# A change to a kernel

A Trainium2 kernel in raw Bass. Each change is traced through the code before it is run; then its result is given, and at the end why.

## The inputs

From the reference program:

~~~python
kernel_name = 'mk_xattn_ffn_d1_seqx_r4_a66b46'
~~~

The reference program's inputs, by name, type and shape:

~~~text
x: float32 [2, 1024, 256]
ctx_1024: float32 [2, 154, 256]
L0_xattn_proj_q: float32 [16, 256, 64]
L0_xattn_bias_q: float32 [1, 16, 1, 64]
L0_xattn_proj_k: float32 [16, 256, 64]
L0_xattn_bias_k: float32 [1, 16, 1, 64]
L0_xattn_proj_v: float32 [16, 256, 64]
L0_xattn_bias_v: float32 [1, 16, 1, 64]
L0_xattn_w_out: float32 [256, 1024]
L0_ffn_w_gate: float32 [704, 256]
L0_ffn_w_up: float32 [704, 256]
L0_ffn_w_down: float32 [256, 704]
~~~

## The kernel

This version passes the check below. Parts that the changes do not touch are left out, as marked.

~~~python
from contextlib import ExitStack
import numpy as np
import concourse.bass as bass
from concourse import mybir
ALU = mybir.AluOpType
ACT = mybir.ActivationFunctionType
AX = mybir.AxisListType
F32 = mybir.dt.float32
F16 = mybir.dt.float16
I32 = mybir.dt.int32
P = 128
B, N, D = 2, 1024, 256
L = 154
H, DK = 16, 64
F = 704
BLOCK = 16
EPS = 1e-5
KC = D // P
STEPS = N // P
PAIRS = H // 2
PW = 2 * L
QUADS = PAIRS // 2
QW = 2 * PW
SC = H * L
CHUNKS = -(-SC // P)
SCP = CHUNKS * P
GROUPS = CHUNKS // 4
W1 = 2 * F
W1T = W1 // P
GU = F // 2
FC = -(-F // P)
FP_ = FC * P
WALL = W1T * D + KC * F
WSLICE = WALL // STEPS
WS = 16.0
VWS = 1.0 / 16.0
VW_SCALE = WS * WS * VWS
LOGIT = 1.0 / (WS * WS * DK ** 0.5)
# ... lines 39 to 44 stand in the diff
def exists(i):
    return not isinstance(i, int) or 0 <= i < STEPS
def wait(eng, sem, value):
# ... lines 48 to 57 stand in the diff
        def sb(name, shape, dt):
            return ctx.enter_context(nc.sbuf_tensor(name, shape, dt))
        def sem(name):
            return ctx.enter_context(nc.semaphore(name))
        xs = sb("xs", [P, B, STEPS, D], F32)
        wq_h = sb("wq_h", [P, KC, H * DK], F16)
        wq_l = sb("wq_l", [P, KC, H * DK], F16)
        kbd_h = sb("kbd_h", [P, B, PAIRS, PW], F16)
        kbd_l = sb("kbd_l", [P, B, PAIRS, PW], F16)
        vw = sb("vw", [P, B, CHUNKS, 2 * D], F16)
        wot_h = sb("wot_h", [P, PAIRS, D], F16)
        wot_l = sb("wot_l", [P, PAIRS, D], F16)
        wffn = sb("wffn", [P, WALL], F32)
# ... lines 71 to 83 left out
        RAW = H * KC * DK
        arena = sb("arena", [P, 6 * RAW], F32)
# ... lines 86 to 93 left out
        pT = arena[:, PT0:PT0 + GROUPS * 512].bitcast(F16).rearrange("p (a g n) -> p a g n", a=2, g=GROUPS)
        QT0 = PT0 + GROUPS * 512
        assert QT0 + 2 * WSLICE <= 6 * RAW
        wtmp = [arena[:, QT0 + j * WSLICE:QT0 + (j + 1) * WSLICE] for j in range(2)]
        wtmp.append(sb("wtmp2", [P, WSLICE], F32)[:, :])
        arena2 = sb("arena2", [P, 4 * B * SCP], F16)
# ... lines 100 to 103 left out
        def take(n):
            cursor[0] += n
            assert cursor[0] <= 2 * B * SCP
            return a2[:, cursor[0] - n:cursor[0]]
        w1_h, w1_l = (take(KC * W1 // 2).bitcast(F16).rearrange("p (c n) -> p c n", c=KC) for _ in range(2))
        wdT = take(FC * D).bitcast(F16).rearrange("p (c n) -> p c n", c=FC)
# ... lines 110 to 120 stand in the diff
        x_tmp = tuple(arena[:, RAW + 3 * F + j * D:RAW + 3 * F + (j + 1) * D] for j in range(3))
        ps = ctx.enter_context(nc.psum_tensor("ps", [P, 8, 512], F32))
        T_BANK, O_BANK, Q_BANK = 4, 6, 7
        HT_BANK, XT_BANK, D_BANK = 4, 6, 7
        RING = 6
        ld_ctx, ld_k, ld_v, ld_o = sem("ld_ctx"), sem("ld_k"), sem("ld_v"), sem("ld_o")
        ld_x, ld_q, ld_ffn, ld_bias = sem("ld_x"), sem("ld_q"), sem("ld_ffn"), sem("ld_bias")
        ident_zero, ident_ready = sem("ident_zero"), sem("ident_ready")
        kbd_zero, vbd_zero, pad_zero = sem("kbd_zero"), sem("vbd_zero"), sem("pad_zero")
        bias_ready = sem("bias_ready")
        w_high, w_low = sem("w_high"), sem("w_low")
        job_mm, job_high, job_low = sem("job_mm"), sem("job_high"), sem("job_low")
        stats_done, ln_step, root = sem("stats_done"), sem("ln_step"), sem("root")
        xn_ready, xt_mm, xt_high, xt_low = sem("xn_ready"), sem("xt_mm"), sem("xt_high"), sem("xt_low")
        q_mm, q_high, q_low = sem("q_mm"), sem("q_high"), sem("q_low")
# ... lines 136 to 150 stand in the diff
        J_K = J_CTX + KC
        J_WO = J_K + PAIRS
        J_V = J_WO + PAIRS // 2
        J_VW = J_V + PAIRS
        J_END = J_VW + B * CHUNKS // 2
        WT_JOBS = [("w1", c, j) for c in range(KC) for j in range(0, W1T, 4)] + \
                  [("wd", 0, j) for j in range(0, FC, 2)]
        def bank(n):
# ... lines 159 to 164 stand in the diff
        wd_tiles = wffn[:, W1T * D:WALL].rearrange("p (r f) -> p r f", r=KC)
        block = ctx.enter_context(nc.Block())
        @block.sync
        def _(sp):
            sp.dma_start(ctx_rows, ctx_in.rearrange("b (s p) d -> p (b s) d", p=L // 2)).then_inc(ld_ctx, 16)
# ... lines 170 to 184 left out
            sp.dma_start(w_tiles[0:rest, full], w_gate[full * P:F, :]).then_inc(ld_ffn, 16)
            sp.dma_start(w_tiles[rest:P, full], w_up[0:P - rest, :]).then_inc(ld_ffn, 16)
            sp.dma_start(w_tiles[:, full + 1:], w_up[P - rest:F, :].rearrange("(j p) d -> p j d", p=P)).then_inc(ld_ffn, 16)
            sp.dma_start(wd_tiles, w_down.rearrange("(r p) f -> p r f", p=P)).then_inc(ld_ffn, 16)
            def store(i):
                for s in range(B):
                    wait(sp, y_ready, 2 * i + s + 1)
                    sp.dma_start(out[s, bass.ds(i * P, P), :], y[:, s, :]).then_inc(stored[s], 16)
            with sp.Fori(0, STEPS) as i:
                store(i)
            for s in range(B):
                sp.wait_ge(stored[s], 16 * STEPS)
        @block.tensor
        def _(pe):
            def three(o, a_h, a_l, b_h, b_l, start, stop):
                pe.matmul(o, a_h, b_h, start=start, stop=False)
                pe.matmul(o, a_h, b_l, start=False, stop=False)
                return pe.matmul(o, a_l, b_h, start=False, stop=stop)
            def free(n):
                wait(pe, job_low, n - RING + 1)
# ... lines 205 to 239 left out
            pe.wait_ge(job_low, J_VW)
# ... lines 241 to 252 left out
            def turn_x(i):
                pe.wait_ge(xn_ready, i + 1)
                wait(pe, q_low, QUADS * i)
                v = xn[:, :, :].rearrange("p s (d c) -> p s c d", c=KC)
                for c in range(KC):
                    for s in range(B):
                        last = pe.transpose(ps[:, Q_BANK, (2 * c + s) * P:(2 * c + s + 1) * P], v[:, s, c], ident[:, :])
                last.then_inc(xt_mm, 1)
            def query(i, j):
                if j == 0:
                    pe.wait_ge(xt_low, i + 1)
                else:
                    pe.wait_ge(q_low, QUADS * i + j)
# ... lines 266 to 271 left out
            def score(i, s, j):
                n = QUADS * (2 * i + s) + j
                if s == 0:
                    pe.wait_ge(q_low, QUADS * i + j + 1)
                wait(pe, exp_done, n - 1)
                for k in range(2):
                    p = 2 * j + k
                    last = three(ps[:, 2 * (j % 2) + k, 0:PW], q_h[:, p, s * P:(s + 1) * P], q_l[:, p, s * P:(s + 1) * P],
                                 kbd_h[:, s, p], kbd_l[:, s, p], True, True)
                last.then_inc(scored, 1)
            def turn_p(i, s, g):
                pe.wait_ge(normed, QUADS * (2 * i + s) + last_quad(g) + 1)
                wait(pe, pt_low, GROUPS * (2 * i + s) + g - 1)
                for k in range(4):
                    last = pe.transpose(ps[:, T_BANK + (s + g) % 2, k * P:(k + 1) * P],
                                        prob[:, s, g * 512 + k * P:g * 512 + (k + 1) * P], ident[:, :])
                last.then_inc(pt_mm, 1)
            def mix(i, s, g):
                if g == 0:
                    wait(pe, x1_ready, 2 * i + s)
# ... lines 292 to 326 stand in the diff
                query(0, j)
            pe.wait_ge(job_low, J_END)
# ... lines 329 to 334 stand in the diff
                wait(pe, wt_low, n - 3)
                o = ps[:, n % 4, :]
                if kind == "w1":
                    for k in range(min(4, W1T - j0)):
                        last = pe.transpose(o[:, k * P:(k + 1) * P], w_tiles[:, j0 + k, c * P:(c + 1) * P], ident[:, :])
                else:
                    for k in range(2):
                        m = min(P, F - (j0 + k) * P)
                        for r in range(KC):
                            last = pe.transpose(o[0:m, k * D + r * P:k * D + (r + 1) * P],
                                                wd_tiles[:, r, (j0 + k) * P:(j0 + k) * P + m], ident[:, :])
                last.then_inc(wt_mm, 1)
            def turn_xq(i, s):
                t = 2 * i + s
                pe.wait_ge(xq_done, t + 1)
                wait(pe, xqt_low, t)
                for c in range(KC):
                    last = pe.transpose(ps[:, XT_BANK, c * P:(c + 1) * P], xq[:, s, c * P:(c + 1) * P], ident[:, :])
                last.then_inc(xqt_mm, 1)
            def gate_up(i, s):
                t = 2 * i + s
                pe.wait_ge(xqt_low, t + 1)
                wait(pe, hid_ready, t)
                for m in range(4):
                    for c in range(KC):
                        last = three(ps[:, m, 0:GU], xnT_h[:, c, 0:P], xnT_l[:, c, 0:P],
                                     w1_h[:, c, m * GU:(m + 1) * GU], w1_l[:, c, m * GU:(m + 1) * GU],
                                     c == 0, c == KC - 1)
                last.then_inc(gu_mm, 1)
            def turn_h(i, s):
                t = 2 * i + s
                pe.wait_ge(hq_done, t + 1)
                wait(pe, ht_low, t)
                for c in range(FC):
                    last = pe.transpose(ps[:, HT_BANK + c // 4, (c % 4) * P:(c % 4 + 1) * P],
                                        hq[:, c * P:(c + 1) * P], ident[:, :])
                last.then_inc(ht_mm, 1)
            def down(i, s):
                t = 2 * i + s
# ... lines 374 to 397 stand in the diff
                act.wait_ge(ld, 16)
                v = raw[name].rearrange("p (h c k) -> p c h k", c=KC, k=DK)
                for c in range(KC):
                    last = act.activation(high[:, c].rearrange("p (h k) -> p h k", h=H), v[:, c], ACT.Copy, scale=WS)
# ... lines 402 to 418 left out
            for j in range(PAIRS // 2):
                act.wait_ge(job_mm, J_WO + j + 1)
                act.activation(wot_h[:, 2 * j:2 * j + 2].rearrange("p a d -> p (a d)"), bank(J_WO + j),
                               ACT.Copy, scale=WS).then_inc(job_high, 1)
# ... lines 423 to 429 left out
            for n in range(J_VW, J_END):
                c = 2 * ((n - J_VW) % (CHUNKS // 2))
                act.wait_ge(job_mm, n + 1)
                act.activation(vw[:, (n - J_VW) // (CHUNKS // 2), c:c + 2, 0:D],
                               bank(n).rearrange("p (k d) -> p k d", k=2), ACT.Copy, scale=VWS).then_inc(job_high, 1)
            def x_high(i):
                act.wait_ge(xt_mm, i + 1)
                act.activation(xnT_h[:, :, :].rearrange("p c t -> p (c t)"), ps[:, Q_BANK, :], ACT.Copy).then_inc(xt_high, 1)
            def q_high_part(i, j):
                act.wait_ge(q_mm, QUADS * i + j + 1)
                for k in range(2):
                    last = act.activation(q_h[:, 2 * j + k], ps[:, Q_BANK, k * 256:(k + 1) * 256], ACT.Identity,
                                          bias=biasT[:, 2 * j + k:2 * j + k + 1])
                last.then_inc(q_high, 1)
            def exps(i, s, j):
                act.wait_ge(ebias_ready, QUADS * (2 * i + s) + j + 1)
                for k in range(4):
                    h = 4 * j + k
                    last = act.activation(prob[:, s, h * L:(h + 1) * L],
                                          ps[:, 2 * (j % 2) + k // 2, (k % 2) * L:(k % 2 + 1) * L],
                                          ACT.Exp, bias=ebias[:, s, h:h + 1], scale=LOGIT,
                                          accum_out=rsum[:, s, h:h + 1])
                last.then_inc(exp_done, 1)
            def p_high(i, s, g):
                t = 2 * i + s
                act.wait_ge(pt_mm, GROUPS * t + g + 1)
                wait(act, mixed, GROUPS * (t - 1) + g + 1)
                act.activation(pT[:, 0, g, :], ps[:, T_BANK + (s + g) % 2, :], ACT.Copy).then_inc(pt_high, 1)
            def attention(i):
# ... lines 459 to 481 stand in the diff
            act.wait_ge(pad_zero, 1)
            for j in range(QUADS):
                exps(0, 0, j)
            steps(act, attention)
# ... lines 486 to 488 left out
            for n, (kind, c, j0) in enumerate(WT_JOBS):
                act.wait_ge(wt_mm, n + 1)
                o = ps[:, n % 4, :]
                if kind == "w1":
                    w = min(4, W1T - j0) * P
                    act.activation(w1_h[:, c, j0 * P:j0 * P + w], o[:, 0:w], ACT.Copy, scale=FS).then_inc(wt_high, 1)
# ... lines 495 to 499 left out
            def xq_high(i, s):
                act.wait_ge(xqt_mm, 2 * i + s + 1)
                act.activation(xnT_h[:, :, 0:P], ps[:, XT_BANK, 0:D].rearrange("p (c t) -> p c t", c=KC),
                               ACT.Copy).then_inc(xqt_high, 1)
            def silu_gate(i, s):
                act.wait_ge(gu_mm, 2 * i + s + 1)
                act.activation(silu.rearrange("p (m n) -> p m n", m=2), ps[:, 0:2, 0:GU], ACT.Silu,
                               scale=1.0 / FS).then_inc(silu_done, 1)
            def h_high(i, s):
                act.wait_ge(ht_mm, 2 * i + s + 1)
                act.activation(hT_h, ps[:, HT_BANK:HT_BANK + 2, :].rearrange("p a n -> p (a n)")[:, 0:FP_],
# ... lines 511 to 524 stand in the diff
                dve.wait_ge(ld, 16)
                dve.wait_ge(w_high, n)
                v = raw[name].rearrange("p (h c k) -> p c h k", c=KC, k=DK)
                for c in range(KC):
                    last = dve.scalar_tensor_tensor(low[:, c].rearrange("p (h k) -> p h k", h=H), v[:, c], WS,
                                                    high[:, c].rearrange("p (h k) -> p h k", h=H),
                                                    ALU.mult, ALU.subtract)
                last.then_inc(w_low, 1)
            dve.wait_ge(job_mm, J_BIAS + 1)
            dve.tensor_scalar(biasT[:, :], bank(J_BIAS)[:, 0:3 * PAIRS], WS, None, ALU.mult).then_inc(bias_ready, 1)
            dve.wait_ge(bias_ready, 1)
            dve.tensor_scalar(ln[:, 7, 0:1], biasT[:, 0:1], 1.0, None, ALU.mult).then_inc(job_low, 1)
# ... lines 537 to 552 left out
            for j in range(PAIRS // 2):
                dve.wait_ge(job_high, J_WO + j)
                dve.scalar_tensor_tensor(wot_l[:, 2 * j:2 * j + 2].rearrange("p a d -> p (a d)"), bank(J_WO + j), WS,
                                         wot_h[:, 2 * j:2 * j + 2].rearrange("p a d -> p (a d)"),
                                         ALU.mult, ALU.subtract).then_inc(job_low, 1)
# ... lines 558 to 565 left out
            def layernorm(base):
                st = stats[:, :, :].rearrange("p t k -> p k t")
                n, k = base, base // 11
                dve.tensor_tensor(ln[:, 0], st[:, 1], st[:, 4], ALU.add).then_inc(ln_step, 1)
                dve.tensor_tensor(ln[:, 1], st[:, 1], st[:, 4], ALU.subtract).then_inc(ln_step, 1)
                dve.tensor_tensor(ln[:, 2], st[:, 2], st[:, 5], ALU.add).then_inc(ln_step, 1)
                dve.wait_ge(ln_step, n + 3)
                dve.tensor_scalar(ln[:, MEAN], ln[:, 0], 0.5, None, ALU.mult).then_inc(ln_step, 1)
                dve.scalar_tensor_tensor(ln[:, 3], ln[:, 1], 0.25, ln[:, 1], ALU.mult, ALU.mult).then_inc(ln_step, 1)
                dve.tensor_scalar(ln[:, 4], ln[:, 2], 1.0 / D, EPS, ALU.mult, ALU.add).then_inc(ln_step, 1)
                dve.wait_ge(ln_step, n + 6)
                dve.tensor_tensor(ln[:, 5], ln[:, 4], ln[:, 3], ALU.add).then_inc(ln_step, 1)
                dve.wait_ge(root, 2 * k + 1)
                dve.reciprocal(ln[:, 7], ln[:, 6]).then_inc(ln_step, 1)
                dve.wait_ge(ln_step, n + 8)
                dve.tensor_tensor(ln[:, 7], ln[:, 7], ln[:, 5], ALU.mult).then_inc(ln_step, 1)
                dve.wait_ge(ln_step, n + 9)
                dve.scalar_tensor_tensor(ln[:, 6], ln[:, 7], 1.0, ln[:, 6], ALU.mult, ALU.add).then_inc(ln_step, 1)
                dve.wait_ge(ln_step, n + 10)
                dve.tensor_scalar(ln[:, 7], ln[:, 6], 0.5, None, ALU.mult).then_inc(root, 1)
                dve.wait_ge(root, 2 * k + 2)
                dve.reciprocal(ln[:, RSTD], ln[:, 7]).then_inc(ln_step, 1)
                dve.wait_ge(ln_step, n + 11)
            def vw_low(n):
                c = 2 * ((n - J_VW) % (CHUNKS // 2))
                b = (n - J_VW) // (CHUNKS // 2)
                dve.wait_ge(job_high, n)
                dve.scalar_tensor_tensor(vw[:, b, c:c + 2, D:2 * D], bank(n).rearrange("p (k d) -> p k d", k=2), VWS,
                                         vw[:, b, c:c + 2, 0:D], ALU.mult, ALU.subtract).then_inc(job_low, 1)
# ... lines 595 to 598 left out
            dve.wait_ge(stats_done, 2 * STEPS)
            layernorm(0)
            def normalise_x(i):
                for s in range(B):
                    last = dve.tensor_scalar(xn[:, s], xs[:, s, bass.ds(i, 1), :].rearrange("p o d -> p (o d)"),
                                             ln[:, MEAN, bass.ds(s * STEPS + i, 1)], ln[:, RSTD, bass.ds(s * STEPS + i, 1)],
                                             ALU.subtract, ALU.mult)
                last.then_inc(xn_ready, 1)
            def x_low(i):
                dve.wait_ge(xt_high, i + 1)
                dve.tensor_tensor(xnT_l[:, :, :].rearrange("p c t -> p (c t)"), ps[:, Q_BANK, :],
                                  xnT_h[:, :, :].rearrange("p c t -> p (c t)"), ALU.subtract).then_inc(xt_low, 1)
            def q_low_part(i, j):
                dve.wait_ge(q_high, QUADS * i + j + 1)
                for k in range(2):
                    last = dve.scalar_tensor_tensor(q_l[:, 2 * j + k], ps[:, Q_BANK, k * 256:(k + 1) * 256],
                                                    biasT[:, 2 * j + k:2 * j + k + 1], q_h[:, 2 * j + k],
                                                    ALU.add, ALU.subtract)
                last.then_inc(q_low, 1)
            def row_max(i, s, j):
                n = QUADS * (2 * i + s) + j + 1
                dve.wait_ge(scored, n)
                v = ps[:, 2 * (j % 2):2 * (j % 2) + 2, 0:PW].rearrange("p a (u n) -> p a u n", u=2)
                dve.tensor_reduce(negmax[:, s, 4 * j:4 * j + 4].rearrange("p (a u) -> p a u", a=2), v, AX.X, ALU.max,
                                  negate=True).then_inc(max_done, 1)
                dve.wait_ge(max_done, n)
                dve.tensor_scalar(ebias[:, s, 4 * j:4 * j + 4], negmax[:, s, 4 * j:4 * j + 4], LOGIT, None,
                                  ALU.mult).then_inc(ebias_ready, 1)
            def inverse(i, s, j):
                dve.wait_ge(exp_done, QUADS * (2 * i + s) + j + 1)
                dve.reciprocal(rinv[:, s, 4 * j:4 * j + 4], rsum[:, s, 4 * j:4 * j + 4]).then_inc(rinv_ready, 1)
            def p_low(i, s, g):
                dve.wait_ge(pt_high, GROUPS * (2 * i + s) + g + 1)
                dve.tensor_tensor(pT[:, 1, g, :], ps[:, T_BANK + (s + g) % 2, :], pT[:, 0, g, :],
                                  ALU.subtract).then_inc(pt_low, 1)
            def add_attention(i, s):
# ... lines 635 to 698 stand in the diff
                q_low_part(0, j)
            for j in range(QUADS):
                row_max(0, 0, j)
# ... lines 702 to 707 stand in the diff
                dve.wait_ge(wt_high, n + 1)
                o = ps[:, n % 4, :]
                if kind == "w1":
                    w = min(4, W1T - j0) * P
                    dve.scalar_tensor_tensor(w1_l[:, c, j0 * P:j0 * P + w], o[:, 0:w], FS, w1_h[:, c, j0 * P:j0 * P + w],
                                             ALU.mult, ALU.subtract).then_inc(wt_low, 1)
                else:
                    for k in range(2):
                        m = min(P, F - (j0 + k) * P)
# ... lines 717 to 730 stand in the diff
                                  xnT_h[:, :, 0:P], ALU.subtract).then_inc(xqt_low, 1)
# ... lines 732 to 744 stand in the diff
                                         HS, hT_h, ALU.mult, ALU.subtract).then_inc(ht_low, 1)
            def finish(i, s):
                t = 2 * i + s
# ... lines 748 to 774 stand in the diff
        @block.gpsimd
        def _(pool):
            pool.memset(ident[:, :], 0.0).then_inc(ident_zero, 1)
            pool.wait_ge(ident_zero, 1)
            pool.affine_select(out=ident[:, :], in_=ident[:, :], compare_op=ALU.not_equal, fill=1.0, base=0,
# ... lines 780 to 784 left out
            pool.wait_ge(job_mm, J_VW)
            pool.memset(prob[:, :, SC:SCP], 0.0).then_inc(pad_zero, 1)
            def norm(i, s, j):
                pool.wait_ge(rinv_ready, QUADS * (2 * i + s) + j + 1)
# ... lines 789 to 833 stand in the diff
def kernel(**inputs):
    import numpy as _np
    import concourse.bacc as _bacc
    from concourse import mybir as _mybir
# ... lines 838 to 844 left out
    args.append(nc.dram_tensor("out_dram", (B, N, D), _mybir.dt.float32, kind="ExternalOutput").ap())
# ... lines 846 to 848 left out
~~~

## The check

Each version is built for the chip and then run in the instruction-level simulator with its race detector on. The run must end, and the outputs must be finite and agree with the reference within bounds. A version can fail by a data race, a semaphore race, a deadlock, NaN or inf, wrong values, a read of memory that it has not written, or a refusal by the build. The simulator fills memory that was never written with NaN and refuses most reads of bytes that still belong to an earlier tile.

## Change 1, to the kernel above

~~~diff
--- before.py
+++ after.py
@@ -39,6 +39,7 @@
 FS = 32.0
 HS = 16.0
 MAGIC = 1.5 * 2.0 ** 22
+SIXTH = float(np.float32(1) / np.float32(6))
 BELOW = 1.0 - 2.0 ** -24
 def shift(i, s, d):
     return i + (s + d) // 2, (s + d) % 2
@@ -48,10 +49,12 @@
     if not isinstance(value, int) or value > 0:
         eng.wait_ge(sem, value)
 def steps(eng, body, first=1, last=STEPS - 1):
-    body(0)
+    for i in range(first):
+        body(i)
     with eng.Fori(first, last) as i:
         body(i)
-    body(STEPS - 1)
+    for i in range(last, STEPS):
+        body(i)
 def xattn_ffn_kernel(nc, x, ctx_in, proj_q, bias_q, proj_k, bias_k, proj_v, bias_v, w_out,
                      w_gate, w_up, w_down, out):
     with ExitStack() as ctx:
@@ -110,11 +113,11 @@
         hq = take(FP_)
         hT_h, hT_l = (take(FP_ // 2).bitcast(F16) for _ in range(2))
         silu = take(F)
-        hid = take(F)
+        hid = arena[:, RAW + 3 * F + 3 * D:RAW + 5 * F + 3 * D].rearrange("p (s n) -> p s n", s=2)
         h_v, h_e, h_m = (arena[:, RAW + j * F:RAW + (j + 1) * F] for j in range(3))
         y = take(2 * D).rearrange("p (s n) -> p s n", s=2)
         xq = take(2 * D).rearrange("p (s n) -> p s n", s=2)
-        blk = sb("blk", [P, 3, 3, F // BLOCK], F32)
+        blk = sb("blk", [P, 3, 2, 3, F // BLOCK], F32)
         vw16 = vw[:, B - 1].rearrange("p c n -> p (c n)")
         cT_h, cT_l = (vw16[:, j * KC * B * L:(j + 1) * KC * B * L].rearrange("p (c n) -> p c n", c=KC) for j in range(2))
         ctx_rows = vw16[0:L // 2, 2 * KC * B * L:2 * KC * B * L + 4 * B * D].bitcast(F32).rearrange("p (j d) -> p j d", j=2 * B)
@@ -136,15 +139,18 @@
         scored, max_done, ebias_ready = sem("scored"), sem("max_done"), sem("ebias_ready")
         exp_done, rinv_ready, normed = sem("exp_done"), sem("rinv_ready"), sem("normed")
         pt_mm, pt_high, pt_low = sem("pt_mm"), sem("pt_high"), sem("pt_low")
-        mixed, half_added, x1_ready = sem("mixed"), sem("half_added"), sem("x1_ready")
-        wquant, wq_round, wq_done = sem("wquant"), sem("wq_round"), sem("wq_done")
+        mixed, x1_ready = sem("mixed"), sem("x1_ready")
+        wscaled, wvalued, wgrid = sem("wscaled"), sem("wvalued"), sem("wgrid")
+        wq_round, wq_done = sem("wq_round"), sem("wq_done")
         wt_mm, wt_high, wt_low, pad2_zero = sem("wt_mm"), sem("wt_high"), sem("wt_low"), sem("pad2_zero")
-        xnorm, xquant, xq_round, xq_done = sem("xnorm"), sem("xquant"), sem("xq_round"), sem("xq_done")
+        xnorm, xscaled, xvalued, xgrid = sem("xnorm"), sem("xscaled"), sem("xvalued"), sem("xgrid")
+        xq_round, xq_done = sem("xq_round"), sem("xq_done")
         xqt_mm, xqt_high, xqt_low = sem("xqt_mm"), sem("xqt_high"), sem("xqt_low")
         gu_mm, silu_done, hid_ready = sem("gu_mm"), sem("silu_done"), sem("hid_ready")
-        hquant, hq_round, hq_done = sem("hquant"), sem("hq_round"), sem("hq_done")
+        hscaled, hvalued, hgrid = sem("hscaled"), sem("hvalued"), sem("hgrid")
+        hq_round, hq_done = sem("hq_round"), sem("hq_done")
         ht_mm, ht_high, ht_low = sem("ht_mm"), sem("ht_high"), sem("ht_low")
-        down_mm, y_half, y_ready = sem("down_mm"), sem("y_half"), sem("y_ready")
+        down_mm, y_ready = sem("down_mm"), sem("y_ready")
         stored = [sem("stored0"), sem("stored1")]
         J_BIAS = 0
         J_CTX = 1
@@ -159,6 +165,8 @@
             return ps[:, n % RING, :]
         def pairs_of(c):
             return [p for p in range(PAIRS) if PW * p < P * (c + 1) and PW * (p + 1) > P * c]
+        def spread(k, s, r, n):
+            return blk[:, k, s, r, 0:n // BLOCK].unsqueeze(2).to_broadcast([P, n // BLOCK, BLOCK])
         def last_quad(g):
             return min(QUADS - 1, (512 * g + 511) // QW)
         w_tiles = wffn[:, 0:W1T * D].rearrange("p (j d) -> p j d", j=W1T)
@@ -292,35 +300,23 @@
                 pe.wait_ge(pt_low, GROUPS * (2 * i + s) + g + 1)
                 for k in range(4):
                     c = 4 * g + k
-                    pe.matmul(ps[:, O_BANK, :], pT[:, 0, g, k * P:(k + 1) * P], vw[:, s, c, :], start=c == 0, stop=False)
-                    last = pe.matmul(ps[:, O_BANK, D:2 * D], pT[:, 1, g, k * P:(k + 1) * P], vw[:, s, c, 0:D],
-                                     start=False, stop=c == CHUNKS - 1)
+                    last = three(ps[:, O_BANK, 0:D], pT[:, 0, g, k * P:(k + 1) * P], pT[:, 1, g, k * P:(k + 1) * P],
+                                 vw[:, s, c, 0:D], vw[:, s, c, D:2 * D], c == 0, c == CHUNKS - 1)
                 last.then_inc(mixed, 1)
             def attention(i):
                 n = i + 1
                 for s in range(B):
                     ni, ns = shift(i, s, 1)
-                    nxt = exists(ni)
-                    q = s == 0 and exists(n)
-                    if nxt: score(ni, ns, 0)
-                    turn_p(i, s, 0)
-                    if q: turn_x(n)
-                    turn_p(i, s, 1)
-                    if nxt: score(ni, ns, 1)
-                    mix(i, s, 0)
-                    turn_p(i, s, 2)
-                    if q: query(n, 0)
-                    if nxt: score(ni, ns, 2)
-                    mix(i, s, 1)
-                    turn_p(i, s, 3)
-                    if q: query(n, 1)
-                    mix(i, s, 2)
-                    if nxt: score(ni, ns, 3)
-                    turn_p(i, s, 4)
-                    if q: query(n, 2)
-                    mix(i, s, 3)
-                    if q: query(n, 3)
-                    mix(i, s, 4)
+                    for g in range(GROUPS):
+                        if g < QUADS and exists(ni): score(ni, ns, g)
+                        turn_p(i, s, g)
+                        if s == 0 and g == 1 and exists(n): turn_x(n)
+                        if s == 0 and g >= 2 and exists(n): query(n, g - 2)
+                        if s == 1 and g == 1 and exists(n): query(n, QUADS - 1)
+                        if g > 0:
+                            mix(i, s, g - 1)
+                        elif exists(shift(i, s, -1)[0]):
+                            mix(*shift(i, s, -1), GROUPS - 1)
             pe.wait_ge(w_low, 3)
             turn_x(0)
             for j in range(QUADS):
@@ -329,6 +325,7 @@
             for j in range(QUADS):
                 score(0, 0, j)
             steps(pe, attention)
+            mix(STEPS - 1, 1, GROUPS - 1)
             pe.wait_ge(wq_done, STEPS)
             pe.wait_ge(x1_ready, 2 * STEPS)
             for n, (kind, c, j0) in enumerate(WT_JOBS):
@@ -374,24 +371,23 @@
                 pe.wait_ge(ht_low, t + 1)
                 wait(pe, y_ready, t)
                 for c in range(FC):
-                    pe.matmul(ps[:, D_BANK, :], hT_h[:, c * P:(c + 1) * P], wdT[:, c, :], start=c == 0, stop=False)
-                    last = pe.matmul(ps[:, D_BANK, D:2 * D], hT_l[:, c * P:(c + 1) * P], wdT[:, c, 0:D],
-                                     start=False, stop=c == FC - 1)
+                    last = three(ps[:, D_BANK, 0:D], hT_h[:, c * P:(c + 1) * P], hT_l[:, c * P:(c + 1) * P],
+                                 wdT[:, c, 0:D], wdT[:, c, D:2 * D], c == 0, c == FC - 1)
                 last.then_inc(down_mm, 1)
             def ffn(i):
                 for s in range(B):
-                    pi, pp = shift(i, s, -1)
-                    ni, ns = shift(i, s, 1)
+                    before = shift(i, s, -2)
+                    after = shift(i, s, 1)
                     gate_up(i, s)
-                    if exists(ni): turn_xq(ni, ns)
-                    if exists(pi):
-                        turn_h(pi, pp)
-                        down(pi, pp)
+                    if exists(before[0]): turn_h(*before)
+                    if exists(after[0]): turn_xq(*after)
+                    if exists(before[0]): down(*before)
             pe.wait_ge(wt_low, len(WT_JOBS))
             turn_xq(0, 0)
             steps(pe, ffn)
-            turn_h(STEPS - 1, 1)
-            down(STEPS - 1, 1)
+            for s in range(B):
+                turn_h(STEPS - 1, s)
+                down(STEPS - 1, s)
         @block.scalar
         def _(act):
             def split_proj(name, high, ld):
@@ -459,23 +455,12 @@
                 n = i + 1
                 for s in range(B):
                     ni, ns = shift(i, s, 1)
-                    nxt = exists(ni)
-                    q = s == 0 and exists(n)
-                    if nxt: exps(ni, ns, 0)
-                    p_high(i, s, 0)
-                    if q: x_high(n)
-                    p_high(i, s, 1)
-                    if nxt: exps(ni, ns, 1)
-                    p_high(i, s, 2)
-                    if q: q_high_part(n, 0)
-                    if nxt: exps(ni, ns, 2)
-                    p_high(i, s, 3)
-                    if q: q_high_part(n, 1)
-                    if nxt: exps(ni, ns, 3)
-                    p_high(i, s, 4)
-                    if q:
-                        q_high_part(n, 2)
-                        q_high_part(n, 3)
+                    for g in range(GROUPS):
+                        if g > 0 and exists(ni): exps(ni, ns, g - 1)
+                        p_high(i, s, g)
+                        if s == 0 and g == 1 and exists(n): x_high(n)
+                        if s == 0 and g >= 2 and exists(n): q_high_part(n, g - 2)
+                        if s == 1 and g == 1 and exists(n): q_high_part(n, QUADS - 1)
             x_high(0)
             for j in range(QUADS):
                 q_high_part(0, j)
@@ -511,14 +496,15 @@
                                ACT.Copy, scale=HS).then_inc(ht_high, 1)
             def ffn(i):
                 for s in range(B):
-                    pi, pp = shift(i, s, -1)
-                    ni, ns = shift(i, s, 1)
+                    before = shift(i, s, -2)
+                    after = shift(i, s, 1)
                     silu_gate(i, s)
-                    if exists(ni): xq_high(ni, ns)
-                    if exists(pi): h_high(pi, pp)
+                    if exists(before[0]): h_high(*before)
+                    if exists(after[0]): xq_high(*after)
             xq_high(0, 0)
             steps(act, ffn)
-            h_high(STEPS - 1, 1)
+            for s in range(B):
+                h_high(STEPS - 1, s)
         @block.vector
         def _(dve):
             def split_proj(name, high, low, ld, n):
@@ -635,64 +621,46 @@
                 t = 2 * i + s + 1
                 xv = xs[:, s, bass.ds(i, 1), :].rearrange("p o d -> p (o d)")
                 dve.wait_ge(mixed, GROUPS * t)
-                dve.scalar_tensor_tensor(xv, ps[:, O_BANK, 0:D], 1.0 / VW_SCALE, xv, ALU.mult, ALU.add).then_inc(half_added, 1)
-                dve.wait_ge(half_added, t)
-                dve.scalar_tensor_tensor(xv, ps[:, O_BANK, D:2 * D], 1.0 / VW_SCALE, xv, ALU.mult, ALU.add).then_inc(x1_ready, 1)
+                dve.scalar_tensor_tensor(xv, ps[:, O_BANK, 0:D], 1.0 / VW_SCALE, xv, ALU.mult, ALU.add).then_inc(x1_ready, 1)
                 dve.wait_ge(x1_ready, t)
                 row_stats(s, i).then_inc(stats_done, 1)
-            def quantise(src, n, k, tmp, done, base):
-                amax, scale, inv = (blk[:, k, r, 0:n // BLOCK] for r in range(3))
+            def block_scales(src, n, k, s, done, t):
+                amax, scale, inv = (blk[:, k, s, r, 0:n // BLOCK] for r in range(3))
+                dve.tensor_reduce(amax, src.rearrange("p (b e) -> p b e", e=BLOCK), AX.X, ALU.max,
+                                  apply_absolute_value=True).then_inc(done, 1)
+                dve.wait_ge(done, 3 * t + 1)
+                dve.tensor_scalar(scale, amax, SIXTH, 1e-12, ALU.mult, ALU.max).then_inc(done, 1)
+                dve.wait_ge(done, 3 * t + 2)
+                dve.reciprocal(inv, scale).then_inc(done, 1)
+            def to_grid(tmp, valued, done, t):
                 v, e, m = tmp
-                src3 = src.rearrange("p (b e) -> p b e", e=BLOCK)
-                dve.tensor_reduce(amax, src3, AX.X, ALU.max, apply_absolute_value=True).then_inc(done, 1)
-                dve.wait_ge(done, base + 1)
-                dve.tensor_scalar(scale, amax, float(np.float32(1) / np.float32(6)), 1e-12, ALU.mult, ALU.max).then_inc(done, 1)
-                dve.wait_ge(done, base + 2)
-                dve.reciprocal(inv, scale).then_inc(done, 1)
-                dve.wait_ge(done, base + 3)
-                dve.tensor_tensor(v.rearrange("p (b e) -> p b e", e=BLOCK), src3,
-                                  inv.unsqueeze(2).to_broadcast([P, n // BLOCK, BLOCK]), ALU.mult).then_inc(done, 1)
-                dve.wait_ge(done, base + 4)
+                dve.wait_ge(valued, t + 1)
                 dve.tensor_scalar(e.bitcast(I32), v.bitcast(I32), 0x7F800000, None, ALU.bitwise_and).then_inc(done, 1)
-                dve.wait_ge(done, base + 5)
+                dve.wait_ge(done, 3 * t + 1)
                 dve.tensor_scalar(m, e, 1.0, MAGIC, ALU.max, ALU.mult).then_inc(done, 1)
-                dve.wait_ge(done, base + 6)
+                dve.wait_ge(done, 3 * t + 2)
                 dve.scalar_tensor_tensor(e, v, BELOW, m, ALU.mult, ALU.add).then_inc(done, 1)
             def attention(i):
                 n = i + 1
                 for s in range(B):
                     ni, ns = shift(i, s, 1)
-                    nxt = exists(ni)
-                    q = s == 0 and exists(n)
-                    if q: normalise_x(n)
-                    if nxt: row_max(ni, ns, 0)
-                    p_low(i, s, 0)
-                    if q: x_low(n)
-                    p_low(i, s, 1)
-                    if nxt:
-                        row_max(ni, ns, 1)
-                        inverse(ni, ns, 0)
-                    p_low(i, s, 2)
-                    if q: q_low_part(n, 0)
-                    if nxt:
-                        row_max(ni, ns, 2)
-                        inverse(ni, ns, 1)
-                    p_low(i, s, 3)
-                    if q: q_low_part(n, 1)
-                    if nxt:
-                        row_max(ni, ns, 3)
-                        inverse(ni, ns, 2)
-                    p_low(i, s, 4)
-                    if q:
-                        q_low_part(n, 2)
-                        q_low_part(n, 3)
-                    if nxt: inverse(ni, ns, 3)
-                    if s == 1:
-                        wait(dve, wq_done, i)
-                        quantise(wffn[:, bass.ds(i * WSLICE, WSLICE)], WSLICE, 0, wtmp, wquant, 7 * i)
-                    add_attention(i, s)
-            for n in range(J_VW, J_END):
-                vw_low(n)
+                    for g in range(GROUPS):
+                        if s == 0 and g == 0 and exists(n): normalise_x(n)
+                        if g == 1 and exists(shift(i, s, -1)[0]): add_attention(*shift(i, s, -1))
+                        if g < QUADS and exists(ni): row_max(ni, ns, g)
+                        if g > 0 and exists(ni): inverse(ni, ns, g - 1)
+                        p_low(i, s, g)
+                        if s == 0 and g == 1 and exists(n): x_low(n)
+                        if s == 0 and g >= 2 and exists(n): q_low_part(n, g - 2)
+                        if s == 1 and g == 0:
+                            block_scales(wffn[:, bass.ds(i * WSLICE, WSLICE)], WSLICE, 0, 0, wscaled, i)
+                        if s == 1 and g == 1 and exists(n): q_low_part(n, QUADS - 1)
+                        if s == 1 and g == 3:
+                            w = wffn[:, bass.ds(i * WSLICE, WSLICE)].rearrange("p (b e) -> p b e", e=BLOCK)
+                            dve.wait_ge(wscaled, 3 * i + 3)
+                            dve.tensor_tensor(wtmp[0].rearrange("p (b e) -> p b e", e=BLOCK), w,
+                                              spread(0, 0, 2, WSLICE), ALU.mult).then_inc(wvalued, 1)
+                            to_grid(wtmp, wvalued, wgrid, i)
             normalise_x(0)
             x_low(0)
             for j in range(QUADS):
@@ -702,6 +670,7 @@
                 inverse(0, 0, j)
             dve.wait_ge(ld_ffn, 80)
             steps(dve, attention)
+            add_attention(STEPS - 1, 1)
             dve.wait_ge(stats_done, 4 * STEPS)
             layernorm(11)
             for n, (kind, c, j0) in enumerate(WT_JOBS):
@@ -717,14 +686,14 @@
                         last = dve.scalar_tensor_tensor(wdT[0:m, j0 + k, D:2 * D], o[0:m, k * D:(k + 1) * D], FS,
                                                         wdT[0:m, j0 + k, 0:D], ALU.mult, ALU.subtract)
                     last.then_inc(wt_low, 1)
-            def quantise_x(i, s):
+            def scales_x(i, s):
                 t = 2 * i + s
+                wait(dve, xqt_mm, t - 1)
                 dve.tensor_scalar(xq[:, s], xs[:, s, bass.ds(i, 1), :].rearrange("p o d -> p (o d)"),
                                   ln[:, MEAN, bass.ds(s * STEPS + i, 1)], ln[:, RSTD, bass.ds(s * STEPS + i, 1)],
                                   ALU.subtract, ALU.mult).then_inc(xnorm, 1)
                 dve.wait_ge(xnorm, t + 1)
-                wait(dve, xq_done, t)
-                quantise(xq[:, s], D, 1, x_tmp, xquant, 7 * t)
+                block_scales(xq[:, s], D, 1, s, xscaled, t)
             def xq_low(i, s):
                 dve.wait_ge(xqt_high, 2 * i + s + 1)
                 dve.tensor_tensor(xnT_l[:, :, 0:P], ps[:, XT_BANK, 0:D].rearrange("p (c t) -> p c t", c=KC),
@@ -732,13 +701,11 @@
             def hidden(i, s):
                 t = 2 * i + s
                 dve.wait_ge(silu_done, t + 1)
-                dve.scalar_tensor_tensor(hid.rearrange("p (m n) -> p m n", m=2), ps[:, 2:4, 0:GU], 1.0 / FS,
+                dve.scalar_tensor_tensor(hid[:, s].rearrange("p (m n) -> p m n", m=2), ps[:, 2:4, 0:GU], 1.0 / FS,
                                          silu.rearrange("p (m n) -> p m n", m=2), ALU.mult, ALU.mult).then_inc(hid_ready, 1)
-            def quantise_h(i, s):
-                t = 2 * i + s
-                dve.wait_ge(hid_ready, t + 1)
-                wait(dve, hq_done, t)
-                quantise(hid, F, 2, (h_v, h_e, h_m), hquant, 7 * t)
+            def scales_h(i, s):
+                dve.wait_ge(hid_ready, 2 * i + s + 1)
+                block_scales(hid[:, s], F, 2, s, hscaled, 2 * i + s)
             def h_low(i, s):
                 dve.wait_ge(ht_high, 2 * i + s + 1)
                 dve.scalar_tensor_tensor(hT_l, ps[:, HT_BANK:HT_BANK + 2, :].rearrange("p a n -> p (a n)")[:, 0:FP_],
@@ -748,27 +715,28 @@
                 dve.wait_ge(down_mm, t + 1)
                 wait(dve, stored[s], 16 * i)
                 xv = xs[:, s, bass.ds(i, 1), :].rearrange("p o d -> p (o d)")
-                dve.scalar_tensor_tensor(y[:, s], ps[:, D_BANK, 0:D], 1.0 / (HS * FS), xv, ALU.mult, ALU.add).then_inc(y_half, 1)
-                dve.wait_ge(y_half, t + 1)
-                dve.scalar_tensor_tensor(y[:, s], ps[:, D_BANK, D:2 * D], 1.0 / (HS * FS), y[:, s],
-                                         ALU.mult, ALU.add).then_inc(y_ready, 1)
+                dve.scalar_tensor_tensor(y[:, s], ps[:, D_BANK, 0:D], 1.0 / (HS * FS), xv, ALU.mult, ALU.add).then_inc(y_ready, 1)
             def ffn(i):
                 for s in range(B):
-                    pi, pp = shift(i, s, -1)
-                    p2, pp2 = shift(i, s, -2)
-                    ni, ns = shift(i, s, 1)
-                    n2, ns2 = shift(i, s, 2)
-                    if exists(pi): quantise_h(pi, pp)
-                    if exists(p2): finish(p2, pp2)
+                    third, second, first = shift(i, s, -3), shift(i, s, -2), shift(i, s, -1)
+                    after, later = shift(i, s, 1), shift(i, s, 2)
+                    if exists(third[0]): finish(*third)
+                    if exists(first[0]): scales_h(*first)
+                    if exists(later[0]): scales_x(*later)
                     hidden(i, s)
-                    if exists(ni): xq_low(ni, ns)
-                    if exists(n2): quantise_x(n2, ns2)
-                    if exists(pi): h_low(pi, pp)
-            quantise_x(0, 0)
-            quantise_x(0, 1)
+                    if exists(second[0]): h_low(*second)
+                    if exists(after[0]): xq_low(*after)
+                    if exists(first[0]): to_grid((h_v, h_e, h_m), hvalued, hgrid, 2 * first[0] + first[1])
+                    if exists(later[0]): to_grid(x_tmp, xvalued, xgrid, 2 * later[0] + later[1])
+            for s in range(B):
+                scales_x(0, s)
+                to_grid(x_tmp, xvalued, xgrid, s)
             xq_low(0, 0)
-            steps(dve, ffn)
-            quantise_h(STEPS - 1, 1)
+            steps(dve, ffn, first=2)
+            finish(STEPS - 2, 1)
+            scales_h(STEPS - 1, 1)
+            h_low(STEPS - 1, 0)
+            to_grid((h_v, h_e, h_m), hvalued, hgrid, 2 * STEPS - 1)
             finish(STEPS - 1, 0)
             h_low(STEPS - 1, 1)
             finish(STEPS - 1, 1)
@@ -789,45 +757,52 @@
                 v = prob[:, s, j * QW:(j + 1) * QW].rearrange("p (h n) -> p h n", h=4)
                 pool.tensor_tensor(v, v, rinv[:, s, 4 * j:4 * j + 4].unsqueeze(2).to_broadcast([P, 4, L]),
                                    ALU.mult).then_inc(normed, 1)
-            def round_off(dst, n, k, tmp, done, done_at, rounded, out_done, t, dst_free=None):
+            def value(src, n, k, s, tmp, scaled, valued, t):
+                pool.wait_ge(scaled, 3 * t + 3)
+                pool.tensor_tensor(tmp[0].rearrange("p (b e) -> p b e", e=BLOCK), src.rearrange("p (b e) -> p b e", e=BLOCK),
+                                   spread(k, s, 2, n), ALU.mult).then_inc(valued, 1)
+            def round_off(dst, n, k, s, tmp, grid, rounded, done, t):
                 _, e, m = tmp
-                pool.wait_ge(done, done_at)
+                pool.wait_ge(grid, 3 * t + 3)
                 pool.tensor_tensor(e, e, m, ALU.subtract).then_inc(rounded, 1)
                 pool.wait_ge(rounded, t + 1)
-                if dst_free is not None:
-                    wait(pool, *dst_free)
                 pool.tensor_tensor(dst.rearrange("p (b e) -> p b e", e=BLOCK), e.rearrange("p (b e) -> p b e", e=BLOCK),
-                                   blk[:, k, 1, 0:n // BLOCK].unsqueeze(2).to_broadcast([P, n // BLOCK, BLOCK]),
-                                   ALU.mult).then_inc(out_done, 1)
+                                   spread(k, s, 1, n), ALU.mult).then_inc(done, 1)
             for j in range(QUADS):
                 norm(0, 0, j)
             def attention(i):
+                w = wffn[:, bass.ds(i * WSLICE, WSLICE)]
                 for s in range(B):
                     ni, ns = shift(i, s, 1)
-                    if exists(ni):
-                        for j in range(QUADS):
-                            norm(ni, ns, j)
-                    if s == 1:
-                        round_off(wffn[:, bass.ds(i * WSLICE, WSLICE)], WSLICE, 0, wtmp, wquant, 7 * i + 7,
-                                  wq_round, wq_done, i)
+                    if exists(ni): norm(ni, ns, 0)
+                    for j in range(1, QUADS):
+                        if exists(ni): norm(ni, ns, j)
+                    if s == 1: round_off(w, WSLICE, 0, 0, wtmp, wgrid, wq_round, wq_done, i)
             steps(pool, attention)
             pool.memset(wdT[:, FC - 1, :].bitcast(F32), 0.0)
             pool.memset(hq[:, F:FP_], 0.0).then_inc(pad2_zero, 1)
+            h_tmp = (h_v, h_e, h_m)
+            def value_x(i, s):
+                value(xq[:, s], D, 1, s, x_tmp, xscaled, xvalued, 2 * i + s)
             def round_x(i, s):
-                t = 2 * i + s
-                round_off(xq[:, s], D, 1, x_tmp, xquant, 7 * t + 7, xq_round, xq_done, t)
+                round_off(xq[:, s], D, 1, s, x_tmp, xgrid, xq_round, xq_done, 2 * i + s)
+            def value_h(i, s):
+                value(hid[:, s], F, 2, s, h_tmp, hscaled, hvalued, 2 * i + s)
             def round_h(i, s):
-                t = 2 * i + s
-                round_off(hq[:, 0:F], F, 2, (h_v, h_e, h_m), hquant, 7 * t + 7, hq_round, hq_done, t, (ht_mm, t))
+                wait(pool, ht_mm, 2 * i + s)
+                round_off(hq[:, 0:F], F, 2, s, h_tmp, hgrid, hq_round, hq_done, 2 * i + s)
             def ffn(i):
                 for s in range(B):
-                    pi, pp = shift(i, s, -1)
-                    n2, ns2 = shift(i, s, 2)
-                    if exists(pi): round_h(pi, pp)
-                    if exists(n2): round_x(n2, ns2)
-            round_x(0, 0)
-            round_x(0, 1)
+                    first, later = shift(i, s, -1), shift(i, s, 2)
+                    if exists(first[0]): value_h(*first)
+                    if exists(later[0]): value_x(*later)
+                    if exists(first[0]): round_h(*first)
+                    if exists(later[0]): round_x(*later)
+            for s in range(B):
+                value_x(0, s)
+                round_x(0, s)
             steps(pool, ffn)
+            value_h(STEPS - 1, 1)
             round_h(STEPS - 1, 1)
 _INS = ['x', 'ctx_1024', 'L0_xattn_proj_q', 'L0_xattn_bias_q', 'L0_xattn_proj_k', 'L0_xattn_bias_k',
         'L0_xattn_proj_v', 'L0_xattn_bias_v', 'L0_xattn_w_out', 'L0_ffn_w_gate', 'L0_ffn_w_up', 'L0_ffn_w_down']
~~~

### Trace

1. The diff, in order.
- Constants and `steps`: `SIXTH` is new, and heads and tails are unrolled from `first` and `last`.
- Buffers: `hid` moves from `arena2` to `arena` with two halves, and `blk` gains an axis of 2.
- Semaphores: `half_added`, `y_half`, `wquant`, `xquant` and `hquant` go. The scaled/valued/grid triples come.
- `spread` is a new broadcast view of `blk`.
- PE: `mix` and `down` use `three` into 256 columns. Attention is a loop over g with the last mix delayed, and ffn delays `turn_h`/`down` by two tiles.
- ACT: the same reordering for `exps`, `p_high`, `h_high` and `xq_high`.
- DVE: in `add_attention` and `finish` one `scalar_tensor_tensor` each replaces two. `quantise` is split into `block_scales` and `to_grid`, attention is reordered, and two lines before `normalise_x(0)` go. The ffn is reordered with `first=2`.
- Pool: `value` takes the multiply, and `round_off` is reshaped.

2. `steps`. With the default `first=1`, `last=7`, the bodies are 0, then 1..6 in the loop, then 7. With `first=2` they are 0, 1, then 2..6, then 7. In DVE ffn the deepest shift is -3: for s=0, `(0-3)//2 = -2`, so loop trip 2 gives tile row 0, while trips 0 and 1 are integers that `exists` filters. PE ffn uses -2, so trip 1 gives row 0. Shift +2 at trip 6 gives row 7. Every index lands in range.

3. Does the new `hid` leave its arena or meet its neighbours? `RAW` = 16*2*64 = 2048 and F = 704. `h_v, h_e, h_m` span 2048..4160, `x_tmp` 4160..4928, and `hid` 4928..6336, which needs 2*704 = 1408 columns. The arena has 12288 columns. The three ranges are disjoint, and their users are all in the ffn phase, behind `wt_low`. `blk` grows from 1584 to 3168 bytes per partition, a small growth.

4. `three` in `mix`. `GROUPS` = 5 and `CHUNKS` = 20: c=0 starts and c=19 stops, accumulating pT_h·vw_h, pT_h·vw_l and pT_l·vw_h in `O_BANK` columns 0..255. The Trainium skill's PSUM page says the first matmul of a group clears the bits and later ones add. The three terms are those that the two old halves summed, so one `scalar_tensor_tensor` replaces two. `down` does the same with `wdT`. `add_attention` reads one PSUM tensor and one SBUF tensor, which is within the one-PSUM-input limit.

5. Attention order between PE and DVE: can the delayed last mix block? At tile t, g=0, PE issues `turn_p(g=0)` and then `mix` of tile t-1, group 4, bringing `mixed` to 5t. DVE at g=1 runs `add_attention(t-1)`, which waits `mixed >= 5t` and raises `x1_ready` to t. PE at g=1 reaches `mix(i, s, 0)` with its wait `x1_ready >= t`. For t=1: mixed 5, x1_ready 1. For t=15 likewise 75 and 15; after the loops one `mix` and one `add_attention` finish tile 15. No cycle here.

6. Every removed block needs its increments listed. From DVE go
`for n in range(J_VW, J_END):` / `vw_low(n)`.
They stood between the old attention body and `normalise_x(0)`. `vw_low` itself stays defined: it waits `job_high >= n`, writes `vw[:, b, c:c + 2, D:2 * D]`, and does `.then_inc(job_low, 1)`. Is it called from another place in the new text? The plus lines run from `to_grid(wtmp, wvalued, wgrid, i)` straight to `normalise_x(0)`, `x_low(0)`, `q_low_part`, `row_max`, `inverse` and `steps(dve, attention)`. None calls it, and neither do the new `attention`, `block_scales` or the ffn tail.

7. Could the left-out lines after the definition (595 to 598) call it? They are unchanged and were there in the passing version, beside the removed loop. A second pass over the same jobs there would have raised `job_low` twice per job, making `free` and the `J_END` wait meaningless. They precede `dve.wait_ge(stats_done, 2 * STEPS)`, whose first 16 increments have no printed issuer, so statistics fit there. The removed loop is therefore taken as the only call.

8. The numbers. `J_END - J_VW` = B*CHUNKS//2 = 2*20//2 = 20, so 20 increments of `job_low` vanish. Every earlier job contributes one, so the count reaches J_VW and stops: PE has `pe.wait_ge(job_low, J_VW)` before the VW jobs. Who waits for more? `free(n)` is `wait(pe, job_low, n - RING + 1)` with RING = 6; if the left-out VW jobs use it, n = J_VW + 5 needs J_VW and passes, while n = J_VW + 6 needs J_VW + 1 and stops. Independently of those lines, the printed `pe.wait_ge(job_low, J_END)` needs J_VW + 20.

9. Can anything else supply it? The ACT side of these jobs increments `job_high` only. The new DVE code increments `wscaled`, `wvalued`, `wgrid` and others, never `job_low`. PE cannot reach `score(0, 0, j)`, so `scored` stays 0, DVE blocks at the latest in `row_max(0, 0, 0)` on `dve.wait_ge(scored, n)`, and ACT blocks at the latest in `exps(0, 0, 0)` on `ebias_ready`. Pool blocks on `rinv_ready`, and SP on `y_ready >= 1`. All engines wait for ever.

10. Does something fail earlier? With the loop gone, DVE reaches `normalise_x(0)` without the `job_high` waits, so it writes `xn` while VW jobs may be running. Where `xn` lives is in left-out lines, so an alias cannot be shown. The missing low half of `vw` would be read only by `mix`, which PE never reaches. The PE ring stays protected, because unfreed banks stop PE instead of being overwritten.

11. The remaining places, briefly. The Pool `value` operands are `xq`, `hid` and `blk`, all SBUF, which GpSimd may read. `xq` reuse is guarded by `wait(dve, xqt_mm, t - 1)`, which covers tile t-2. `hq` reuse waits `ht_mm >= t`. In `to_grid` the `3 * t` bases match three increments per tile.

12. Weighing: the rewritten pipeline hangs together in the places traced, but the deletion of the `vw_low` loop removes 20 increments that a printed PE wait demands, on every schedule. The forecast is a deadlock at or before `pe.wait_ge(job_low, J_END)`, ahead of any numeric fault. The smaller chances are a race through the unseen place of `xn`, or a call in an unseen line.

Verdict before the run: it deadlocks (chance of passing: 4 in 100).

### Result

The version deadlocked.

~~~text
DeadlockException: Deadlock detected!
simulate(): machine quiescent with 76 timeline(s) still parked — deadlock:
  core 0 I-1949: parked on SemWait { wait: SyncWait { sync_type: semaphore, id: 116, ant_name: Some("job_mm"), wait_mode: sem_ge_imm, wait_value: Some(30), wait_reg: None }, receive_overhead_ns: 8 }
  core 0 I-2536: parked on SemWait { wait: SyncWait { sync_type: semaphore, id: 124, ant_name: Some("xt_high"), wait_mode: sem_ge_imm, wait_value: Some(1), wait_reg: None }, receive_overhead_ns: 7 }
[cut]
~~~

## Trying a fix

Steps 6 and 8 found this: without the `vw_low` loop `job_low` stays at `J_VW` = 23. ACT's parked `job_mm` wait for 30 is VW job 29 = `J_VW + 6`; `xt_high` 1 is DVE's `x_low(0)`. The list is cut. The loop must return before `normalise_x(0)`.

~~~diff
--- before.py
+++ after.py
@@ -662,4 +662,6 @@
                                               spread(0, 0, 2, WSLICE), ALU.mult).then_inc(wvalued, 1)
                             to_grid(wtmp, wvalued, wgrid, i)
+            for n in range(J_VW, J_END):
+                vw_low(n)
             normalise_x(0)
             x_low(0)
~~~

The loop supplies the 20 missing increments, so `job_low` reaches `J_END` = 43, and it also writes the low halves of `vw` that `mix` reads. It stands where the passing version had it and adds no storage. The risk is a fault that the deadlock hid in the new pipeline, such as `hid` meeting an arena tile placed in a left-out line. The printed waits and the order of the tiles hold together, so passing is likely. Chance of passing: 87 in 100.

The patched version passed the check.

The run confirms that the 20 `job_low` increments were what was missing, and that the rewritten attention and feed-forward order ends with values within bounds once they are back; the patched version was not run on a chip. The patch cures the fault and gives up nothing of the new pipeline. One passing run does not show where `xn` or the other left-out buffers lie.

## Why change 1 failed

A wait whose increments no instruction issues never ends, whatever the schedule, so a chip would hang too (not run). The rule comes from the code: `free` and the `J_END` wait count one `job_low` increment for every job. Before the change the loop over `range(J_VW, J_END)` in the DVE stream supplied the last 20. The VW matmul lines are left out, so their use of `free` is inferred; the parked wait fits it exactly.

The trace in hindsight. The forecast was right. Step 6 found the lost loop and step 8 the count, with the stop at job J_VW + 6. The message bears out the conditional part of step 8: PE stopped in the VW jobs, before the `J_END` wait. Step 9 gave latest stopping places only; DVE in fact stopped at `x_low(0)`. Step 7 rested on left-out lines, and the result settles that no unseen call replaces the loop. The passing run bears out the orders traced in steps 2 to 5 and 11. The place of `xn` in step 10 stays open.

To carry over. When a change rewrites a block of one engine's stream, check the lines removed beside it for calls whose increments any engine still waits for, and recount that semaphore up to its largest wait.
